# A change to a kernel

A Trainium2 kernel in raw Bass. Each change is traced through the code before it is run; then its result is given, and at the end why.

## The inputs

From the reference program:

~~~python
kernel_name = 'mk_decoder_preln_d2_seqx_r8_96b17c'
~~~

The reference program's inputs, by name, type and shape:

~~~text
x: float32 [4, 512, 128]
ctx_1024: float32 [4, 32, 128]
mask_1xSxS2_ff0: float32 [1, 512, 32]
mask_BxS2_bf0: bool [4, 32]
L0_attn_W_in: float32 [128, 4096]
L0_attn_b_in: float32 [4096]
L0_attn_W_out: float32 [1024, 128]
L0_attn_b_out: float32 [128]
L0_xattn_kernel_q: float32 [1, 1, 128, 128]
L0_xattn_kernel_k: float32 [1, 1, 128, 128]
L0_xattn_kernel_v: float32 [1, 1, 128, 128]
L0_xattn_bias_q: float32 [128]
L0_xattn_bias_k: float32 [128]
L0_xattn_bias_v: float32 [128]
L0_ffn_q_w: float32 [128, 128]
L0_ffn_q_b: float32 [128]
L0_ffn_k_w: float32 [128, 64]
L0_ffn_k_b: float32 [64]
L0_ffn_v_w: float32 [128, 64]
L0_ffn_v_b: float32 [64]
L0_ffn_o_w: float32 [128, 128]
L0_ffn_o_b: float32 [128]
L0_ffn_router_w: float32 [128, 8]
L0_ffn_router_b: float32 [8]
L0_ffn_w1: float32 [8, 128, 256]
L0_ffn_b1: float32 [8, 256]
L0_ffn_w2: float32 [8, 256, 128]
L0_ffn_b2: float32 [8, 128]
L1_attn_wq: float32 [128, 1024]
L1_attn_wk: float32 [128, 1024]
L1_attn_wv: float32 [128, 1024]
L1_attn_wo: float32 [1024, 128]
L1_attn_q_norm_w: float32 [1024]
L1_attn_k_norm_w: float32 [1024]
L1_xattn_Wq: float32 [128, 128]
L1_xattn_bq: float32 [128]
L1_xattn_Wkv: float32 [128, 256]
L1_xattn_bkv: float32 [256]
L1_xattn_Wout: float32 [128, 128]
L1_xattn_bout: float32 [128]
L1_ffn_w_gate: float32 [352, 128]
L1_ffn_w_up: float32 [352, 128]
L1_ffn_w_down: float32 [128, 352]
~~~

## The kernel

This version passes the check below. Parts that the changes do not touch are left out, as marked.

~~~python
from contextlib import ExitStack
import numpy as np
import concourse.bass as bass
from concourse import mybir
P = 128
B = 4
S = 512
QT = S // P
CK = 32
BANK = 512
BANKS = 8
H0, E0 = 16, 64
PAIRS = H0 // 2
UNITS = B * PAIRS
EPS0 = 1e-4
HC, KPH, HDC = 16, 4, 8
# ... lines 17 to 21 left out
NE, FE = 8, 256
# ... lines 23 to 37 left out
def constant_columns():
    cols = {}
    part = np.arange(P)
    cols["ident"] = np.eye(P)
    half = part // E0
# ... lines 43 to 46 left out
    q_part = np.array([0, 0, 1, 0, 2, 1, 0, 0])[term]
    k_part = np.array([0, 1, 0, 2, 0, 1, 0, 0])[term]
# ... lines 49 to 54 stand in the diff
    cols["xhead"] = (part[:, None] // DX == np.arange(HX)[None, :]).astype(np.float32)
    vmask = np.zeros((P, 4, P))
# ... lines 57 to 59 left out
    cols["turn"] = np.tile(np.arange(NE, 0, -1)[None, :], (P, 1))
# ... lines 61 to 70 left out
    at, places = 0, {}
# ... lines 72 to 83 left out
def after_batch(u, units_after):
# ... lines 85 to 91 stand in the diff
    return ("out0b", B - 1) if v >= EARLY else ("out0", v // PAIRS)
def closes(v):
    return v % PAIRS == PAIRS - 1 or v == EARLY - 1
# ... lines 95 to 100 left out
def cross_scores_job(b, pool):
# ... lines 102 to 131 stand in the diff
        if after_batch(u, 3) is not None:
            jobs += ln_job(1, after_batch(u, 3), "A")
# ... lines 134 to 164 left out
def stage_c_jobs():
    jobs = []
# ... lines 167 to 172 left out
    for n in range(CSTEPS + 20):
# ... lines 174 to 185 left out
        if at_window(n, 23) is not None:
            jobs += [(("cA", at_window(n, 23)), 1, [("c_ao", at_window(n, 23) + 1)], "cS")]
        if at_batch(n, 25) is not None:
# ... lines 189 to 200 stand in the diff
            jobs += [(out_key(EARLY), 1, [("x_new", stream_no(0, 3))], "cS")]
        if n == TAIL["turn22"]:
            jobs += ln_job(2, 2, "cP")
# ... lines 204 to 234 left out
    jobs = [(("yt", 0, m), 1, [("xqk", m + 1)]) for m in range(2)]
# ... lines 236 to 259 left out
def stage_e_jobs():
    jobs = [(("eK", 0), 1, [("e_k", 1)])]
# ... lines 262 to 265 left out
    def scores(n):
        return [(("eS", n), 1, [("e_biased", n + 1)])]
# ... lines 268 to 289 left out
def stage_f_jobs():
    jobs = []
    steps = B * QT // 2
    for n in range(steps):
# ... lines 294 to 297 left out
        if n:
# ... lines 299 to 305 stand in the diff
    for key, size, read, *pool in jobs:
        name = pool[0] if pool else "all"
# ... lines 308 to 318 left out
def decoder_kernel(nc, a, out):
    places, n_consts = constant_places()
    placed = place_jobs(psum_jobs())
    with ExitStack() as ctx:
        def sb(name, shape, dt=F32):
            return ctx.enter_context(nc.sbuf_tensor(name, shape, dt))
        sems = {}
        def sem(name):
            if name not in sems:
                sems[name] = ctx.enter_context(nc.semaphore(name))
            return sems[name]
        PS = ctx.enter_context(nc.psum_tensor("PS", [P, BANKS, BANK], F32))
        full_sem = [ctx.enter_context(nc.semaphore(f"bank_full{k}")) for k in range(BANKS)]
        def bank(key):
            k, size = placed[key][:2]
            return PS[:, k, :] if size == 1 else PS[:, k:k + size, :]
        def full(eng, key):
            k, _, value, _ = placed[key]
            eng.wait_ge(full_sem[k], value)
        C = sb("consts_sb", [P, n_consts])
        def const(name):
            at, n = places[name]
            return C[:, at:at + n]
        ident = const("ident")
        identb = sb("identb", [P, P], BF16)
        X = sb("X", [P, B, QT, P])
        Y = sb("Y", [P, B, QT, P])
        XT = sb("XT", [P, B, S])
        STAT = sb("STAT", [P, B, QT, 6])
        MV = sb("MV", [P, B, QT, 2])
        RSTD = sb("RSTD", [P, B, 2, QT])
        BROW = sb("BROW", [64, P])
# ... lines 351 to 356 stand in the diff
        for name, rows in (("L0_xattn_bias_q", 1), ("L0_xattn_bias_k", 1), ("L0_ffn_o_b", 1),
                           ("L0_ffn_b1", 16), ("L1_attn_q_norm_w", 8), ("L1_attn_k_norm_w", 8),
                           ("L1_xattn_bq", 1), ("L1_xattn_bkv", 2)):
# ... lines 360 to 366 stand in the diff
        Bout = sb("Bout", [P, P])
        XK = sb("XK", [P, 3, P])
        BXV = sb("BXV", [P, P])
# ... lines 370 to 379 left out
        W2 = sb("W2", [P, NE, 2, P])
# ... lines 381 to 387 stand in the diff
            t = ARENA[:, at:at + words]
            if dt != F32:
                t = t.bitcast(dt)
            if len(shape) > 1:
                names = "abcd"[:len(shape)]
# ... lines 393 to 412 stand in the diff
        xv, at = carve(at, [P])
        xtmp, at = carve(at, [P])
        LT, at = carve(at, [S])
        WX, at = carve(at, [2, GROUPS, P])
# ... lines 417 to 422 stand in the diff
        RMX, at = carve(at, [QT, 4])
        TMX, at = carve(at, [2, QT, P], BF16)
        RCP, at = carve(at, [QT, 4])
# ... lines 426 to 431 stand in the diff
        VC1, at = carve(15392, [QT, HC, 32])
        VC = [VC0, VC1]
# ... lines 434 to 436 left out
        at = 0
# ... lines 438 to 444 left out
        WQT, at = carve(at, [3, 3 * P])
# ... lines 446 to 453 left out
        CT, at = carve(at, [B, S])
        assert at <= 8192
        ACC, at = carve(8192, [2, S])
# ... lines 457 to 464 stand in the diff
        GM = flat_kvg[:, 2048:2304].rearrange("p (m d) -> p m d", m=2)
        WGU = flat_kvg[:, 2304:2304 + 2 * FI].rearrange("p (i n) -> p i n", i=2)
        WD = Wout[:, 0:3, :]
        QT1, at = carve(0, [HD1, S])
        KT1, at = carve(at, [HD1, S])
        V1, at = carve(at, [4, HD1 * P])
        SM, at = carve(at, [3, HD1, P])
        PT1, at = carve(at, [2, HD1, P])
        YT1, at = carve(at, [HD1, S])
        XQK, at = carve(at, [2, 2, S])
        YM, at = carve(at, [2, QT, P])
        NM1, at = carve(at, [3, HD1])
        SUM1, at = carve(at, [3, HD1])
        RC1, at = carve(at, [3, HD1])
# ... lines 479 to 481 left out
        BM, at = carve(at, [3, HD1, P])
# ... lines 483 to 485 left out
        at = 0
        for name, n in (("q", P), ("k", P), ("v", P), ("out", P), ("bias_v", P), ("bias_out", P)):
# ... lines 488 to 494 stand in the diff
        VX, at = carve(at, [B, 4, P])
        scores_at = at
        KX, at = carve(at, [B, HX, CK])
        QTX, at = carve(at, [B, S])
        SE, at = carve(at, [3, HX, CK])
        PE1, at = carve(at, [5, HX, CK])
        NME, at = carve(at, [2, HX])
        SUE, at = carve(at, [3, HX])
        RCE, at = carve(at, [3, HX])
        PTE, at = carve(at, [2, 4, S])
        OTE, at = carve(at, [2, S])
# ... lines 506 to 512 left out
        at = at2
        YQ, at = carve(at, [2, QT, P])
        XQT, at = carve(at, [B, S])
        SG, at = carve(at, [2, 2, FI])
        HF, at = carve(at, [2, FI])
        HQ, at = carve(at, [2, 2, FI])
        HQT, at = carve(at, [2, 2, 3 * P])
# ... lines 520 to 529 left out
            sem(name)
# ... lines 531 to 539 stand in the diff
        block = ctx.enter_context(nc.Block())
# ... lines 541 to 565 left out
        def tensor_c(pe, begin, done, ln_turn, tail):
# ... lines 567 to 584 left out
            def shifted(n):
                w, i = divmod(n, 8)
                kt, pair = divmod(i, 2)
# ... lines 588 to 721 left out
                    act.wait_ge(sem("h_done"), UNITS)
                if w >= 2:
                    full(act, ("cA", w - 2))
                act.copy(AOS[:, w % 2], bank(("cV4", w))).then_inc(sem("c_aos"), 1)
# ... lines 726 to 731 left out
                    act.activation(PT[m % PT_SLOTS], bank(("cP", m)), ACT.Exp, scale=0.5).then_inc(sem("c_exp"), 1)
# ... lines 733 to 808 left out
                dve.tensor_reduce(NMX[:, w % 2, t, h:h + 1], bank(("cS", n, j)), AX.X, ALU.max,
                                  negate=True).then_inc(sem("c_max"), 1)
# ... lines 811 to 936 left out
                    pool.wait_ge(sem("ln_y"), norm_no(2, b))
# ... lines 938 to 1173 left out
            def scores(n):
                b, t = divmod(n, QT)
                pe.wait_ge(sem("e_q"), b + 1)
                pe.wait_ge(sem("e_kx"), b + 1)
                o = begin(("eS", n))
                done(pe.matmul(o, QTX[:, b, t * P:(t + 1) * P], KX[:, b].rearrange("p h j -> p (h j)"), start=True, stop=True),
                     ("eS", n))
# ... lines 1181 to 1317 left out
        def quantize_y(dve, link, b, last=0):
            dve.wait_ge(sem("ln_y"), norm_no(5, b))
# ... lines 1320 to 1327 left out
                pool.wait_ge(sem("ln_y"), norm_no(4, b))
# ... lines 1329 to 1356 left out
        def quantize(dve, link, scratch, rows, src, n, dst, name, last=0):
# ... lines 1358 to 1363 left out
            A, M, T = (t[r, 0:n] for t in scratch[1:4])
# ... lines 1365 to 1449 left out
        def vector_f(dve, link, normalize):
            def add(n):
# ... lines 1452 to 1465 left out
        def _(sp):
            for b in range(B):
                if b == 1:
                    sp.dma_start(C[:], a["consts"]).then_inc(sem("consts_in"), 16)
                sp.dma_start(X[:, b], a["x"][b].rearrange("(t p) d -> p t d", p=P)).then_inc(sem(f"x_in{b}"), 16)
            b_in = a["L0_attn_b_in"].rearrange("(r e) -> r e", e=E0)
            for half in range(2):
                sp.dma_start(BROW[:, half * 64:half * 64 + 64], b_in).then_inc(sem("rows_in"), 16)
            w_in = a["L0_attn_W_in"].rearrange("d (h k e) -> d k h e", k=4, e=E0)
            for heads, name in ((slice(0, 2), "win_first_in"), (slice(2, H0), "win_in")):
# ... lines 1476 to 1483 stand in the diff
            sp.dma_start(Wout[:], a["L0_attn_W_out"].rearrange("(c p) d -> p c d", p=P)).then_inc(sem("bcast_in"), 16)
            for name in NCOL:
                src = a[name]
                src = src.rearrange("e (c f) -> (e c) f", f=P) if name == "L0_ffn_b1" else src.rearrange("(r f) -> r f", f=P)
                sp.dma_start(NROW[NCOL[name]:NCOL[name] + src.shape[0], :], src).then_inc(sem("cols_in"), 16)
# ... lines 1489 to 1495 left out
            for t, src in ((QW, a["L0_ffn_q_w"]), (KW, a["L0_ffn_k_w"]), (VW, a["L0_ffn_v_w"]), (OW, a["L0_ffn_o_w"]),
# ... lines 1497 to 1500 left out
                sp.dma_start(t[:], src).then_inc(sem("cw_in"), 16)
            sp.wait_ge(sem("row_set"), 2)
            for t in range(6):
                for side, src in enumerate((a["L0_ffn_q_b"].rearrange("(o g j c) -> o g j c", o=1, g=GROUPS, j=4)[:, :, :, 0:KPH],
                                            a["L0_ffn_k_b"].rearrange("(o g j c) -> o g j c", o=1, g=GROUPS, j=4))):
                    for g in range(GROUPS):
# ... lines 1507 to 1512 stand in the diff
            sp.dma_start(MK8[:], a["mask_BxS2_bf0"].rearrange("b s -> (b s)").partition_broadcast(P)
                         ).then_inc(sem("d_weights_in"), 16)
            sp.wait_ge(sem("x_new"), stream_no(0, B - 1))
# ... lines 1516 to 1534 left out
        def _(pe):
            order = iter(placed)
            def begin(key):
                assert next(order) == key, key
                for name, value in placed[key][3].items():
                    pe.wait_ge(sem(name), value)
                return bank(key)
            def done(mm, key):
                mm.then_inc(full_sem[placed[key][0]], 1)
# ... lines 1544 to 1548 left out
            def ln_turn(k, b):
                pe.wait_ge(sem("ln_y"), norm_no(k, b))
# ... lines 1551 to 1599 stand in the diff
                                   start=True, stop=True)
                done(mm, ("RS", u))
            def out_piece(v):
                p = v % PAIRS
                opens = p == 0 or v == EARLY
                pe.wait_ge(sem("h_done"), v + 1)
# ... lines 1606 to 1636 left out
                pe.wait_ge(sem("xw_in"), 16 * 9)
# ... lines 1638 to 1648 left out
                ln_turn(0, b)
# ... lines 1650 to 1671 stand in the diff
                    out_piece(u - 2)
# ... lines 1673 to 1687 left out
                    turn_biases(pe, begin, done)
# ... lines 1689 to 1700 stand in the diff
                    out_piece(UNITS - 2)
                    out_piece(UNITS - 1)
# ... lines 1703 to 1719 left out
        def _(act):
            def rstd(k, b, eps="eps_ln"):
                act.wait_ge(sem("ln_stats"), norm_no(k, b))
                act.activation(RSTD[:, b, 0], MV[:, b, :, 1], ACT.Ln, bias=const(eps)).then_inc(sem("ln_log"), 1)
                act.wait_ge(sem("ln_log"), norm_no(k, b))
                act.activation(RSTD[:, b, 1], RSTD[:, b, 0], ACT.Exp, scale=-0.5).then_inc(sem("ln_rstd"), 1)
# ... lines 1726 to 1766 stand in the diff
                act.activation(xqT, bank(("xq", b)), ACT.Relu, bias=BN[:, c:c + 1]).then_inc(sem("xq_sb"), 1)
            def cross_scores_out(b):
                full(act, ("xs", b))
                r = slice(b * CK, (b + 1) * CK)
                act.activation(LT[r, :], bank(("xs", b))[r, :], ACT.Relu,
                               scale=float(1 / np.sqrt(P))).then_inc(sem("xs_relu"), 1)
            act.wait_ge(sem("consts_in"), 16)
            act.preload_act_table_set("natural_log_exp_and_others")
            for b in range(B):
# ... lines 1776 to 1783 stand in the diff
                weights(u)
# ... lines 1785 to 1803 left out
                    act.wait_ge(sem("bias_cols"), 2)
# ... lines 1805 to 1808 left out
            def tail(n):
# ... lines 1810 to 1822 left out
                    rstd(2, 3)
# ... lines 1824 to 1830 stand in the diff
            scalar_f(act, rstd)
        @block.vector
        def _(dve):
            steps = [0]
            def link(ins):
                steps[0] += 1
                ins.then_inc(sem("dve_chain"), 1)
                dve.wait_ge(sem("dve_chain"), steps[0])
            def stats(k, b):
# ... lines 1840 to 1843 left out
                for t in range(QT):
                    ins = dve.bn_stats(STAT[:, b, t, :], X[:, b, t, :])
                link(ins)
                for t in range(QT):
                    ins = dve.bn_aggr(MV[:, b, t, :], STAT[:, b, t, :])
                ins.then_inc(sem("ln_stats"), 1)
            def normalize(k, b):
                dve.wait_ge(sem("ln_rstd"), norm_no(k, b))
                dve.wait_ge(sem("ln_stats"), norm_no(k, b))
                for t in range(QT):
                    ins = dve.tensor_scalar(Y[:, b, t, :], X[:, b, t, :], MV[:, b, t, 0:1],
                                            RSTD[:, b, 1, t:t + 1], ALU.subtract, ALU.mult)
                ins.then_inc(sem("ln_y"), 1)
            def layernorm(k):
                for b in range(B):
                    stats(k, b)
# ... lines 1860 to 1889 stand in the diff
                if u >= 3:
                    dve.wait_ge(sem("gr"), u - 2)
                dve.tensor_scalar(GA[:, u % 3, :], bank(("G", u)), BGP[:, p:p + 1], None, ALU.add
                                  ).then_inc(sem("g_sb"), 1)
            def key_norms(u):
                full(dve, ("k2", u))
# ... lines 1896 to 1906 stand in the diff
                dve.wait_ge(sem("gr"), u + 1)
                b, p = divmod(u, PAIRS)
                if u >= 3 and closes(u - 3):
                    full(dve, out_key(u - 3))
                elif u >= 3:
                    dve.wait_ge(sem("out_piece"), open_pieces(u - 3))
                dve.tensor_tensor(HT[:, u % 3, :], bank(("PV", u)), GR, ALU.mult).then_inc(sem("h_done"), 1)
# ... lines 1914 to 1930 left out
            dve.tensor_copy(identb[:], ident).then_inc(sem("identb_ready"), 1)
            full(dve, ("tb", 0))
            dve.tensor_copy(BT0[:], bank(("tb", 0))[:, 0:64]).then_inc(sem("bias_cols"), 1)
            dve.wait_ge(sem("bias_cols"), 1)
            kinds = BT0[:].rearrange("p (q h k) -> p h k q", h=2, k=4)
# ... lines 1936 to 1964 stand in the diff
                        dve.wait_ge(sem("x_biased"), B)
                    add_to_stream(0, b, ("out0", b))
# ... lines 1967 to 1978 left out
                if u == 6:
                    full(dve, ("xv", 0))
                    dve.tensor_tensor(xtmp, bank(("xv", 0))[:, 0:P], BXV[:], ALU.add).then_inc(sem("xv_sum"), 1)
                    dve.wait_ge(sem("xv_sum"), 1)
                    dve.tensor_scalar(xv, xtmp, 0.0, None, ALU.max).then_inc(sem("xv_sb"), 1)
                if u == 28:
# ... lines 1985 to 1992 stand in the diff
                    gated(UNITS - 1)
                if n == TAIL["add2"]:
# ... lines 1995 to 2014 left out
        def _(pool):
            pool.memset(QKROW[:], 0.0).then_inc(sem("row_set"), 1)
            pool.wait_ge(sem("row_set"), 1)
# ... lines 2018 to 2040 stand in the diff
                pool.tensor_tensor(X[:, b], X[:, b], Bout[:].unsqueeze(1).to_broadcast([P, QT, P]),
                                   ALU.add).then_inc(sem("x_biased"), 1)
# ... lines 2043 to 2055 stand in the diff
            pool_c(pool)
# ... lines 2057 to 2075 left out
~~~

## The check

Each version is built for the chip and then run in the instruction-level simulator with its race detector on. The run must end, and the outputs must be finite and agree with the reference within bounds. A version can fail by a data race, a semaphore race, a deadlock, NaN or inf, wrong values, a read of memory that it has not written, or a refusal by the build. The simulator fills memory that was never written with NaN and refuses most reads of bytes that still belong to an earlier tile.

## Change 1, to the kernel above

~~~diff
--- before.py
+++ after.py
@@ -49,6 +49,10 @@
     for name, which in (("q", q_part), ("k", k_part)):
         cols[f"{name}_drops_high"] = (which >= 1).astype(np.float32)[:, None]
         cols[f"{name}_drops_mid"] = (which == 2).astype(np.float32)[:, None]
+    piece = part % 32
+    cols["piece_drops_high"] = (piece >= 1).astype(np.float32)[:, None]
+    cols["piece_drops_mid"] = (piece == 2).astype(np.float32)[:, None]
+    cols["is_piece"] = (piece < 3).astype(np.float32)[:, None]
     cols["eps_w"] = np.full((P, 1), EPS0)
     cols["eps_ln"] = np.full((P, 1), 1e-5)
     cols["eps_rms"] = np.full((P, 1), 1e-6)
@@ -85,7 +89,7 @@
     b, p = divmod(u - units_after - 1, PAIRS)
     return b - 1 if p == 0 and 1 <= b < B else None
 EARLY = UNITS - 2
-TAIL = {"scores2": 1, "values0": 2, "gated30": 6, "sums31": 9, "logits2": 12, "gated31": 13, "out2": 14, "add2": 15,
+TAIL = {"sums30": 1, "scores2": 1, "values0": 2, "inverse30": 3, "gated30": 6, "inverse31": 11, "sums31": 9, "logits2": 12, "gated31": 13, "out2": 14, "add2": 15,
         "pieces": 15, "rstd22": 16, "add3": 16, "rstd13": 18, "normal22": 18, "turn22": 19, "normal13": 20, "turn13": 21,
         "queries3": 24, "scores3": 27, "logits3": 30, "out3": 33, "add33": 34, "rstd23": 35, "normal23": 37, "turn23": 38}
 def out_key(v):
@@ -102,30 +106,43 @@
     return [(("xs", b), 1, [("xs_relu", b + 1)], pool)]
 def cross_out_job(b, pool):
     return [(("xo", b), 1, [("x_new", stream_no(1, b))], pool)]
-def weighted_values_job(u, pool, sums_pool):
-    return [(("PV", u), 1, [("h_done", u + 1)], pool), (("RS", u), 1, [("rs_log", u + 1)], sums_pool)]
+def weighted_values_job(u, pool):
+    return [(("PV", u), 1, [("h_done", u + 1)], pool)]
+def row_sums_job(u, pool):
+    return [(("RS", u), 1, [("rs_inv", u + 1)], pool)]
+def ahead(u):
+    return [v for v in ((1, 2) if u == 0 else (u + 2,)) if v < UNITS]
 def psum_jobs():
     jobs = []
     for b in range(B):
         jobs += ln_job(0, b, "A")
     jobs += [(("tb", 0), 1, [("bias_cols", 1)], "A")]
-    def project_keys(u):
-        return [(("K", u), 1, [("k_sb", 2 * u + 2)], "A"), (("V", u), 1, [("v_sb", u + 1)], "A")]
-    def project_queries(u):
-        return [(("QA", u), 1, [("mq_scaled", 2 * u + 1), ("mq_squared", 2 * u + 1)], "A"),
-                (("QB", u), 1, [("mq_scaled", 2 * u + 2), ("mq_squared", 2 * u + 2)], "A"),
-                (("G", u), 1, [("g_sb", u + 1)], "A")]
+    def project_pair(u):
+        return [(("K", u), 1, [("k_sb", u + 1)], "A"), (("Q", u), 1, [("mq_scaled", u + 1), ("qsq", u + 1)], "A")]
+    def project_values_and_gates(u):
+        return [(("V", u), 1, [("v_sb", u + 1)], "A"), (("G", u), 1, [("g_sb", u + 1)], "A")]
+    def query_norms(u):
+        return [(("q2", u), 1, [("q2_sb", u + 1)], "A")]
     def key_norms(u):
         return [(("k2", u), 1, [("k2_sb", u + 1)], "A")]
-    jobs += project_keys(0) + project_queries(0) + key_norms(0)
+    def scores(u, half):
+        return [(("S", u, c), 1, [("guarded", 8 * u + c + 1)], "A") for c in range(4 * half, 4 * half + 4)]
+    jobs += project_pair(0) + project_values_and_gates(0) + query_norms(0) + key_norms(0)
     for u in range(UNITS):
-        jobs += [(("S", u, c), 1, [("guarded", 8 * u + c + 1)], "A") for c in range(8)]
+        jobs += scores(u, 0)
+        if u >= 2:
+            jobs += row_sums_job(u - 2, "A")
+        jobs += scores(u, 1)
+        if u == 0:
+            jobs += project_pair(1) + query_norms(1) + key_norms(1)
+        if u + 2 < UNITS:
+            jobs += project_pair(u + 2)
         if u + 1 < UNITS:
-            jobs += project_keys(u + 1)
+            jobs += project_values_and_gates(u + 1)
         if u >= 1:
-            jobs += weighted_values_job(u - 1, "A", "A") if u + 1 < UNITS else weighted_values_job(u - 1, "cV4", "cP")
-        if u + 1 < UNITS:
-            jobs += project_queries(u + 1) + key_norms(u + 1)
+            jobs += weighted_values_job(u - 1, "PV" if u + 1 < UNITS else "cV4")
+        if u + 2 < UNITS:
+            jobs += query_norms(u + 2) + key_norms(u + 2)
         if u >= 2 and (u - 2) % PAIRS == 0:
             b = (u - 2) // PAIRS
             jobs += [(("out0", b), 1, [("x_new", stream_no(0, b))] if b < B - 1 else [("x_part", 1)], "out0")]
@@ -189,12 +206,14 @@
             jobs += [(("cT", at_batch(n, 25)), 1, [("c_aot", at_batch(n, 25) + 1)], "cP")]
         if at_batch(n, 27) is not None:
             jobs += [(("cO", at_batch(n, 27)), 1, [("c_mla", at_batch(n, 27) + 1)], "cP")]
+        if n == TAIL["sums30"]:
+            jobs += row_sums_job(UNITS - 2, "cP")
         if n == TAIL["scores2"]:
             jobs += cross_scores_job(2, "cP")
         if n == TAIL["values0"]:
             jobs += values_of(0)
         if n == TAIL["sums31"]:
-            jobs += weighted_values_job(UNITS - 1, "cV4", "cP")
+            jobs += weighted_values_job(UNITS - 1, "cV4") + row_sums_job(UNITS - 1, "cP")
         if n == TAIL["out2"]:
             jobs += cross_out_job(2, "cS")
         if n == TAIL["pieces"]:
@@ -299,7 +318,7 @@
             jobs += [(("fD", n - 1), 1, [("x_final", n)])]
         jobs += [(("fT", n), 2, [("f_ht", n + 1)])]
     return jobs + [(("fD", steps - 1), 1, [("x_final", steps)])]
-POOLS = {"all": range(BANKS), "A": range(0, 7), "out0": range(7, 8), "cS": range(0, 3), "cV4": range(3, 4), "cP": range(4, 8)}
+POOLS = {"all": range(BANKS), "A": range(0, 6), "PV": range(6, 7), "out0": range(7, 8), "cS": range(0, 3), "cV4": range(3, 4), "cP": range(4, 8)}
 def place_jobs(jobs):
     at = {name: 0 for name in POOLS}
     fulls, user, placed = [0] * BANKS, [[]] * BANKS, {}
@@ -351,6 +370,9 @@
         NROW = sb("NROW", [64, P])
         BT0 = sb("BT0", [P, 64])
         BGP = sb("BGP", [P, PAIRS])
+        BQP = sb("BQP", [P, PAIRS])
+        BKP = sb("BKP", [P, PAIRS])
+        PIECES = sb("PIECES", [P, P], BF16)
         BN = sb("BN", [P, 64])
         NCOL = {}
         n = 0
@@ -360,7 +382,7 @@
             NCOL[name] = n
             n += rows
         N_COLS = n
-        WQ = sb("WQ", [P, H0, 2, E0])
+        WQ = sb("WQ", [P, 2, H0, E0])
         WKVG = sb("WKVG", [P, 3, H0, E0])
         Wout = sb("Wout", [P, PAIRS, P])
         BV = sb("BV", [P, H0, E0])
@@ -381,7 +403,7 @@
         B2 = sb("B2", [NE, P])
         QKROW = sb("QKROW", [1, 2 * GROUPS, P])
         BQK = sb("BQK", [P, 2 * GROUPS])
-        ARENA = sb("ARENA", [P, 30900])
+        ARENA = sb("ARENA", [P, 31412])
         def carve(at, shape, dt=F32):
             n = int(np.prod(shape))
             words = n if dt == F32 else n // 2
@@ -393,20 +415,19 @@
                 t = t.rearrange(f"p ({' '.join(names)}) -> p {' '.join(names)}",
                                 **{c: s for c, s in zip(names, shape)})
             return t, at + words
-        D, at = carve(0, [2, 2, QT, S])
+        D, at = carve(0, [2, QT, 2, S])
         MQ, at = carve(at, [2, S])
         SK, at = carve(at, [2, S])
         KSQ, at = carve(at, [S])
         VA, at = carve(at, [3, QT, P])
         GA, at = carve(at, [3, S])
-        LR, at = carve(at, [S])
+        QX, at = carve(at, [S])
         RR, at = carve(at, [S])
         GR, at = carve(at, [S])
         K2, at = carve(at, [2, QT, 2])
         WPAIR, at = carve(at, [2, S])
         WSUM, at = carve(at, [2, 2, S])
         HT, at = carve(at, [3, S])
-        MSK = sb("MSK", [P, QT, P])
         MT, at = carve(at, [S])
         xqT, at = carve(at, [S])
         xkT, at = carve(at, [P])
@@ -417,6 +438,7 @@
         V32, at = carve(at, [2, S])
         HI, at = carve(at, [2, S], BF16)
         R1, at = carve(at, [2, S])
+        MSK = R1[:, 0].rearrange("p (t d) -> p t d", t=QT)
         MID, at = carve(at, [2, S], BF16)
         STK, at = carve(at, [4, 2, S], BF16)
         NMX, at = carve(at, [2, QT, 4])
@@ -426,6 +448,9 @@
         VC0, at = carve(at, [QT, HC, 32])
         PT = [carve(k, [2, S])[0] for k in (0, 1024, 2048, 3072, 8192, 9216, 4096, 5120, 6144, 7168, 10240, 11264)]
         assert len(PT) == PT_SLOTS
+        STKQ, at = carve(30900, [2, S], BF16)
+        QSQ = Y[:, B - 1].rearrange("p t d -> p (t d)")
+        assert at <= 31412
         AOS, at = carve(12288, [2, S])
         AOT, at = carve(at, [S])
         AOTOK, at = carve(at, [2, QT, HC * KPH])
@@ -457,8 +482,11 @@
         TMP, at = carve(at, [2, S])
         H1, at = carve(at, [2, 2, S])
         assert at <= 12288
-        flat_q = WQ[:].rearrange("p h a e -> p (h a e)")
+        flat_q = WQ[:].rearrange("p a h e -> p (a h e)")
         flat_kvg = WKVG[:].rearrange("p k h e -> p (k h e)")
+        R1Q = flat_q[:, 1024:1536]
+        HIQ = flat_q[:, 1536:1792].bitcast(BF16)
+        MIDQ = flat_q[:, 1792:2048].bitcast(BF16)
         WQK1 = [flat_q[:, 0:1024], flat_q[:, 1024:2048]]
         WV1 = flat_kvg[:, 0:1024]
         WO1 = flat_kvg[:, 1024:2048].rearrange("p (h d) -> p h d", h=HD1)
@@ -488,7 +516,7 @@
             EW[name] = flat_w1[:, at:at + n]
             at += n
         MK8 = sb("MK8", [P, B * CK], U8)
-        MB = sb("MB", [P, B, CK])
+        MB = BXV[:].rearrange("p (b c) -> p b c", b=B)
         KTX, at = carve(0, [B, CK])
         CT4, at = carve(at, [B, 4 * CK])
         V4, at = carve(at, [B, P])
@@ -531,9 +559,9 @@
         for b in range(B):
             sem(f"x_in{b}")
         for name in ("bv_in", "cols_in", "win_first_in", "out_done", "consts_in", "win_in", "rows_in",
-                     "bcast_in", "xw_in", "identb_ready", "bias_cols", "ln_stats", "ln_log", "ln_rstd", "ln_y",
+                     "bcast_in", "xw_in", "identb_ready", "pieces_set", "bias_cols", "ln_stats", "ln_log", "ln_rstd", "ln_y",
                      "xt_ready", "dve_chain", "mq_scaled", "mq_squared", "k_sb", "ksq", "v_sb", "g_sb",
-                     "k2_sb", "guarded", "rooted", "logged", "w_ready", "w_paired", "w_summed", "rs_log",
+                     "qsq", "q2_sb", "q_high", "q_rest", "q_mid", "q_stack", "k2_sb", "guarded", "rooted", "logged", "w_ready", "w_paired", "w_summed",
                      "rs_inv", "gr", "h_done", "x_biased", "x_new", "mask_sb", "xk_sb", "xv_sum", "xv_sb",
                      "xq_sb", "xs_relu", "logits"):
             sem(name)
@@ -1476,8 +1504,7 @@
                 if name == "win_in":
                     sp.dma_start(BV[:], a["L0_attn_b_in"].rearrange("(h k e) -> h k e", k=4, e=E0)[:, 2, :]
                                  .partition_broadcast(P)).then_inc(sem("bv_in"), 16)
-                for half in range(2):
-                    sp.dma_start(WQ[:, heads, half, :], w_in[:, 0, heads]).then_inc(sem(name), 16)
+                sp.dma_start(WQ[:, 0, heads], w_in[:, 0, heads]).then_inc(sem(name), 16)
                 for kind in range(3):
                     sp.dma_start(WKVG[:, kind, heads], w_in[:, kind + 1, heads]).then_inc(sem(name), 16)
             sp.dma_start(Bout[:], a["L0_attn_b_out"].partition_broadcast(P)).then_inc(sem("bcast_in"), 16)
@@ -1507,6 +1534,7 @@
                         dst = QKROW[:, side * GROUPS + g, :].rearrange("o (j r) -> o j r", j=4)[:, :, t * KPH:(t + 1) * KPH]
                         sp.dma_start(dst, src[:, g]).then_inc(sem("expand_rows_in"), 16)
             sp.wait_ge(sem("g_sb"), UNITS)
+            sp.wait_ge(sem("q_stack"), UNITS)
             for t, src in ((WQK1[0], a["L1_attn_wq"]), (WQK1[1], a["L1_attn_wk"]), (WV1, a["L1_attn_wv"]),
                            (WO1, a["L1_attn_wo"].rearrange("(h p) d -> p h d", p=P))):
                 sp.dma_start(t, src).then_inc(sem("d_weights_in"), 16)
@@ -1551,49 +1579,60 @@
                 transposes(("ln", k, b), Y[:, b])
             def wpair(p, kind):
                 return WKVG[:, kind, 2 * p:2 * p + 2, :].rearrange("p h e -> p (h e)")
-            def project_keys(u):
+            def project_pair(u):
                 b, p = divmod(u, PAIRS)
                 o = begin(("K", u))
                 done(pe.matmul(o, wpair(p, 0), XT[:, b], start=True, stop=True), ("K", u))
+                o = begin(("Q", u))
+                w = WQ[:, 0, 2 * p:2 * p + 2, :].rearrange("p h e -> p (h e)")
+                done(pe.matmul(o, w, XT[:, b], start=True, stop=True), ("Q", u))
+            def project_values_and_gates(u):
+                b, p = divmod(u, PAIRS)
                 o = begin(("V", u))
                 for kt in range(QT):
                     mm = pe.matmul(o[:, kt * P:(kt + 1) * P], XT[:, b, kt * P:(kt + 1) * P], wpair(p, 1),
                                    start=True, stop=True)
                 done(mm, ("V", u))
-            def project_queries(u):
-                b, p = divmod(u, PAIRS)
-                for hd, key in ((0, "QA"), (1, "QB")):
-                    o = begin((key, u))
-                    w = WQ[:, 2 * p + hd].rearrange("p a e -> p (a e)")
-                    done(pe.matmul(o, w, XT[:, b], start=True, stop=True), (key, u))
                 o = begin(("G", u))
                 done(pe.matmul(o, wpair(p, 2), XT[:, b], start=True, stop=True), ("G", u))
+            def query_norms(u):
+                pe.wait_ge(sem("qsq"), u + 1)
+                o = begin(("q2", u))
+                done(pe.matmul(o, const("pairsum"), QSQ, start=True, stop=True), ("q2", u))
             def key_norms(u):
+                pe.wait_ge(sem("ksq"), u + 1)
                 o = begin(("k2", u))
-                pe.wait_ge(sem("ksq"), 2 * u + 2)
                 for kt in range(QT):
                     mm = pe.matmul(o[:, kt * P:(kt + 1) * P], KSQ[:, kt * P:(kt + 1) * P], const("pairsum"),
                                    start=True, stop=True)
                 done(mm, ("k2", u))
-            def scores(u):
-                pe.wait_ge(sem("mq_scaled"), 2 * u + 2)
-                pe.wait_ge(sem("mq_squared"), 2 * u + 2)
-                pe.wait_ge(sem("k_sb"), 2 * u + 2)
-                for c in range(8):
-                    hd, kt = divmod(c, QT)
-                    o = begin(("S", u, c))
-                    done(pe.matmul(o, SK[:, hd, kt * P:(kt + 1) * P], MQ[:, hd, :], start=True, stop=True),
+            def scores(u, half):
+                if half == 0:
+                    pe.wait_ge(sem("q_stack"), u + 1)
+                    pe.wait_ge(sem("mq_scaled"), u + 1)
+                    pe.wait_ge(sem("k_sb"), u + 1)
+                banks = {}
+                for c in range(4 * half, 4 * half + 4):
+                    g = slice(32 * (2 * (c % 2) + c // 2 % 2), 32 * (2 * (c % 2) + c // 2 % 2) + 32)
+                    banks[c] = begin(("S", u, c))
+                    pe.matmul(banks[c], PIECES[g, :], STKQ[g, u % 2, :], start=True, stop=False)
+                for c in range(4 * half, 4 * half + 4):
+                    kt, hd = divmod(c, 2)
+                    r = slice(64 * hd, 64 * hd + 64)
+                    done(pe.matmul(banks[c], SK[r, u % 2, kt * P:(kt + 1) * P], MQ[r, u % 2, :], start=False, stop=True),
                          ("S", u, c))
             def weighted_values(u):
-                pe.wait_ge(sem("w_ready"), 2 * u + 2)
                 pe.wait_ge(sem("v_sb"), u + 1)
                 o = begin(("PV", u))
                 for kt in range(QT):
+                    if kt % 2 == 0:
+                        pe.wait_ge(sem("w_ready"), 2 * u + kt // 2 + 1)
                     for hd in range(2):
                         mm = pe.matmul(o[hd * 64:hd * 64 + 64, :], VA[:, u % 3, kt, hd * 64:hd * 64 + 64],
-                                       D[:, u % 2, hd, kt, :], start=kt == 0, stop=kt == QT - 1)
+                                       D[:, u % 2, kt, hd, :], start=kt == 0, stop=kt == QT - 1)
                 done(mm, ("PV", u))
-                pe.wait_ge(sem("w_summed"), 2 * u + 2)
+            def row_sums(u):
+                pe.wait_ge(sem("w_summed"), u + 1)
                 o = begin(("RS", u))
                 for hd in range(2):
                     mm = pe.matmul(o[hd * 64:hd * 64 + 64, :], const("ones")[:, 0:64], WSUM[:, u % 2, hd, :],
@@ -1650,22 +1689,32 @@
             pe.wait_ge(sem("rows_in"), 16 * 2)
             o = begin(("tb", 0))
             done(pe.transpose(o[:, 0:64], BROW[:], ident[0:64, 0:64]), ("tb", 0))
-            pe.wait_ge(sem("win_first_in"), 16 * 5)
+            pe.wait_ge(sem("win_first_in"), 16 * 4)
             pe.wait_ge(sem("xt_ready"), 1)
-            project_keys(0)
-            project_queries(0)
+            project_pair(0)
+            project_values_and_gates(0)
+            query_norms(0)
             key_norms(0)
+            pe.wait_ge(sem("pieces_set"), 1)
             for u in range(UNITS):
-                scores(u)
+                scores(u, 0)
+                if u >= 2:
+                    row_sums(u - 2)
+                scores(u, 1)
                 if u == 0:
-                    pe.wait_ge(sem("win_in"), 16 * 5)
+                    pe.wait_ge(sem("win_in"), 16 * 4)
+                    project_pair(1)
+                    query_norms(1)
+                    key_norms(1)
+                if u + 2 < UNITS:
+                    project_pair(u + 2)
                 if u + 1 < UNITS:
-                    project_keys(u + 1)
+                    project_values_and_gates(u + 1)
                 if u >= 1:
                     weighted_values(u - 1)
-                if u + 1 < UNITS:
-                    project_queries(u + 1)
-                    key_norms(u + 1)
+                if u + 2 < UNITS:
+                    query_norms(u + 2)
+                    key_norms(u + 2)
                 if u == 2:
                     pe.wait_ge(sem("bcast_in"), 32)
                 if u >= 2:
@@ -1689,12 +1738,15 @@
                 if u in (29, 30):
                     prepare_heads(pe, begin, done, u - 29)
             def tail(n):
+                if n == TAIL["sums30"]:
+                    row_sums(UNITS - 2)
                 if n == TAIL["scores2"]:
                     cross_scores(2)
                 if n == TAIL["values0"]:
                     project_values(pe, begin, done, 0)
                 if n == TAIL["sums31"]:
                     weighted_values(UNITS - 1)
+                    row_sums(UNITS - 1)
                 if n == TAIL["out2"]:
                     cross_out(2)
                 if n == TAIL["pieces"]:
@@ -1726,41 +1778,19 @@
             def xt_out(k, b):
                 full(act, ("ln", k, b))
                 act.copy(XT[:, b], bank(("ln", k, b))).then_inc(sem("xt_ready"), 1)
-            def squares(u):
-                p = u % PAIRS
-                for hd, key in ((0, "QA"), (1, "QB")):
-                    full(act, (key, u))
-                    r = slice(64, 128) if hd == 0 else slice(0, 64)
-                    c = 4 * (2 * p + hd)
-                    act.activation(MQ[r, hd, :], bank((key, u))[r, :], ACT.Square,
-                                   bias=BT0[r, c:c + 1]).then_inc(sem("mq_squared"), 1)
-            def root(u, hd):
-                act.wait_ge(sem("guarded"), 8 * u + 4 * hd + 4)
-                d = D[:, u % 2, hd].rearrange("p k q -> p (k q)")
-                act.activation(d, d, ACT.Sqrt).then_inc(sem("rooted"), 1)
+            def chunk(u, half):
+                return D[:, u % 2, 2 * half:2 * half + 2].rearrange("p k h q -> p (k h q)")
+            def root(u, half):
+                act.wait_ge(sem("guarded"), 8 * u + 4 * half + 4)
+                act.activation(chunk(u, half), chunk(u, half), ACT.Sqrt).then_inc(sem("rooted"), 1)
             def weights(u):
                 act.preload_act_table_set("natural_log_exp_and_others")
-                for hd in range(2):
-                    d = D[:, u % 2, hd].rearrange("p k q -> p (k q)")
-                    act.wait_ge(sem("rooted"), 2 * u + hd + 1)
-                    act.activation(d, d, ACT.Ln, bias=const("eps_w")).then_inc(sem("logged"), 1)
-                    if hd == 0 and u >= 1:
-                        row_sums(u - 1)
-                    if hd == 0 and u + 1 < UNITS:
-                        squares(u + 1)
-                for hd in range(2):
-                    d = D[:, u % 2, hd].rearrange("p k q -> p (k q)")
-                    act.wait_ge(sem("logged"), 2 * u + hd + 1)
-                    act.activation(d, d, ACT.Exp, scale=-2.0).then_inc(sem("w_ready"), 1)
-            def row_sums(u):
-                full(act, ("RS", u))
-                if u >= 1:
-                    act.wait_ge(sem("rs_inv"), u)
-                act.activation(LR, bank(("RS", u)), ACT.Ln, bias=const("eps_w")).then_inc(sem("rs_log"), 1)
-                act.wait_ge(sem("rs_log"), u + 1)
-                if u >= 1:
-                    act.wait_ge(sem("gr"), u)
-                act.activation(RR, LR, ACT.Exp, scale=-1.0).then_inc(sem("rs_inv"), 1)
+                for half in range(2):
+                    act.wait_ge(sem("rooted"), 2 * u + half + 1)
+                    act.activation(chunk(u, half), chunk(u, half), ACT.Ln, bias=const("eps_w")).then_inc(sem("logged"), 1)
+                for half in range(2):
+                    act.wait_ge(sem("logged"), 2 * u + half + 1)
+                    act.activation(chunk(u, half), chunk(u, half), ACT.Exp, scale=-2.0).then_inc(sem("w_ready"), 1)
             def cross_queries_out(b):
                 full(act, ("xq", b))
                 c = NCOL["L0_xattn_bias_q"]
@@ -1776,8 +1806,6 @@
                 rstd(0, b)
             for b in range(B):
                 xt_out(0, b)
-            act.wait_ge(sem("bias_cols"), 1)
-            squares(0)
             for u in range(UNITS):
                 root(u, 0)
                 root(u, 1)
@@ -1824,7 +1852,6 @@
                 if n == TAIL["turn23"]:
                     xt_out(2, 3)
             cross_scores_out(2)
-            row_sums(UNITS - 1)
             scalar_c(act, rstd, xt_out, tail)
             scalar_d(act, rstd, xt_out)
             scalar_e(act, rstd, xt_out)
@@ -1860,30 +1887,35 @@
                     if b:
                         normalize(k, b - 1)
                 normalize(k, B - 1)
-            def evacuate_keys(u):
+            def evacuate_pair(u):
                 p = u % PAIRS
                 full(dve, ("K", u))
-                for hd in range(2):
-                    r = slice(hd * 64, hd * 64 + 64)
-                    c = 4 * (2 * p + hd) + 1
-                    dve.tensor_scalar(SK[r, hd, :], bank(("K", u))[r, :], BT0[r, c:c + 1], None,
-                                      ALU.add).then_inc(sem("k_sb"), 1)
-                dve.wait_ge(sem("k_sb"), 2 * u + 2)
-                for hd in range(2):
-                    r = slice(hd * 64, hd * 64 + 64)
-                    dve.tensor_tensor(KSQ[r, :], SK[r, hd, :], SK[r, hd, :], ALU.mult).then_inc(sem("ksq"), 1)
+                dve.tensor_scalar(SK[:, u % 2, :], bank(("K", u)), BKP[:, p:p + 1], None, ALU.add
+                                  ).then_inc(sem("k_sb"), 1)
+                full(dve, ("Q", u))
+                dve.tensor_scalar(MQ[:, u % 2, :], bank(("Q", u)), BQP[:, p:p + 1], -2.0, ALU.add, ALU.mult
+                                  ).then_inc(sem("mq_scaled"), 1)
+                dve.wait_ge(sem("k_sb"), u + 1)
+                dve.tensor_tensor(KSQ, SK[:, u % 2, :], SK[:, u % 2, :], ALU.mult).then_inc(sem("ksq"), 1)
+                dve.wait_ge(sem("mq_scaled"), u + 1)
+                dve.scalar_tensor_tensor(out=QSQ, in0=bank(("Q", u)), scalar=BQP[:, p:p + 1], in1=MQ[:, u % 2, :],
+                                         op0=ALU.add, op1=ALU.mult).then_inc(sem("qsq"), 1)
+            def evacuate_values(u):
+                p = u % PAIRS
                 full(dve, ("V", u))
                 dve.tensor_tensor(VA[:, u % 3], bank(("V", u)).rearrange("p (k e) -> p k e", k=QT),
                                   BV[:, 2 * p:2 * p + 2, :].rearrange("p h e -> p (h e)").unsqueeze(1)
                                   .to_broadcast([P, QT, P]), ALU.add).then_inc(sem("v_sb"), 1)
-            def evacuate_queries(u):
-                p = u % PAIRS
-                for hd, key in ((0, "QA"), (1, "QB")):
-                    full(dve, (key, u))
-                    r = slice(hd * 64, hd * 64 + 64)
-                    c = 4 * (2 * p + hd)
-                    dve.tensor_scalar(MQ[r, hd, :], bank((key, u))[r, :], BT0[r, c:c + 1], -2.0,
-                                      ALU.add, ALU.mult).then_inc(sem("mq_scaled"), 1)
+            def query_norms(u):
+                full(dve, ("q2", u))
+                if u:
+                    dve.wait_ge(sem("q_rest"), u)
+                dve.tensor_scalar(QX, bank(("q2", u)), -0.5, None, ALU.mult).then_inc(sem("q2_sb"), 1)
+            def inverse(u):
+                full(dve, ("RS", u))
+                if u >= 1:
+                    dve.wait_ge(sem("gr"), u)
+                dve.reciprocal(RR, bank(("RS", u))).then_inc(sem("rs_inv"), 1)
             def evacuate_gates(u):
                 p = u % PAIRS
                 full(dve, ("G", u))
@@ -1896,11 +1928,14 @@
                 dve.tensor_copy(K2[:, u % 2], bank(("k2", u)).rearrange("p (k h e) -> p k h e", k=QT, h=2)[:, :, :, 0]
                                 ).then_inc(sem("k2_sb"), 1)
             def guard(u, c):
-                hd, kt = divmod(c, QT)
+                kt, hd = divmod(c, 2)
                 if c == 0:
                     dve.wait_ge(sem("k2_sb"), u + 1)
+                    if u >= 2:
+                        full(dve, ("PV", u - 2))
+                        dve.wait_ge(sem("w_paired"), 2 * (u - 2) + 2)
                 full(dve, ("S", u, c))
-                dve.tensor_scalar(D[:, u % 2, hd, kt, :], bank(("S", u, c)), K2[:, u % 2, kt, hd:hd + 1], 1e-30,
+                dve.tensor_scalar(D[:, u % 2, kt, hd, :], bank(("S", u, c)), K2[:, u % 2, kt, hd:hd + 1], 1e-30,
                                   ALU.add, ALU.max).then_inc(sem("guarded"), 1)
             def gated(u):
                 full(dve, ("PV", u))
@@ -1936,29 +1971,38 @@
             for hd in range(2):
                 r = slice(hd * 64, hd * 64 + 64)
                 dve.tensor_copy(BGP[r, :], kinds[r, hd, 3, :])
-            dve.memset(SK[64:128, 0, :], 1.0)
-            dve.memset(SK[0:64, 1, :], 1.0)
-            dve.wait_ge(sem("bias_cols"), 1)
+                dve.tensor_copy(BKP[r, :], kinds[r, hd, 1, :])
+                ins = dve.tensor_copy(BQP[r, :], kinds[r, hd, 0, :])
+            link(ins)
+            dve.tensor_scalar(PIECES[:], const("ones"), const("is_piece"), None, ALU.mult).then_inc(sem("pieces_set"), 1)
+            full(dve, ("ln", 0, B - 1))
+            evacuate_pair(0)
             dve.wait_ge(sem("bv_in"), 16)
-            evacuate_keys(0)
-            evacuate_queries(0)
+            evacuate_values(0)
             evacuate_gates(0)
+            query_norms(0)
             key_norms(0)
             for u in range(UNITS):
                 for c in range(4):
-                    if c == 0 and u >= 2:
-                        full(dve, ("RS", u - 2))
                     guard(u, c)
+                if u >= 2:
+                    inverse(u - 2)
                 for c in range(4, 8):
                     guard(u, c)
+                if u >= 2:
+                    gated(u - 2)
+                if u == 0:
+                    evacuate_pair(1)
+                    query_norms(1)
+                    key_norms(1)
+                if u + 2 < UNITS:
+                    evacuate_pair(u + 2)
                 if u + 1 < UNITS:
-                    evacuate_keys(u + 1)
-                    evacuate_queries(u + 1)
-                if 1 <= u < UNITS - 1:
-                    gated(u - 1)
-                if u + 1 < UNITS:
+                    evacuate_values(u + 1)
                     evacuate_gates(u + 1)
-                    key_norms(u + 1)
+                if u + 2 < UNITS:
+                    query_norms(u + 2)
+                    key_norms(u + 2)
                 if after_batch(u, 0) is not None:
                     b = after_batch(u, 0)
                     if b == 0:
@@ -1985,8 +2029,12 @@
                     expand_weights(dve, link)
             add_to_stream(0, B - 1, ("out0", B - 1), "x_part")
             def tail(n):
+                if n == TAIL["inverse30"]:
+                    inverse(UNITS - 2)
                 if n == TAIL["gated30"]:
                     gated(UNITS - 2)
+                if n == TAIL["inverse31"]:
+                    inverse(UNITS - 1)
                 if n == TAIL["logits2"]:
                     cross_logits(2)
                 if n == TAIL["gated31"]:
@@ -2018,23 +2066,39 @@
             pool.memset(QKROW[:, GROUPS:].rearrange("o g (j r) -> o (g j) r", r=32)[:, :, 24:27], 1.0
                         ).then_inc(sem("row_set"), 1)
             def sum_weights(u):
-                for hd in range(2):
-                    n = 2 * u + hd
-                    pool.wait_ge(sem("w_ready"), n + 1)
-                    if n:
-                        pool.wait_ge(sem("w_summed"), n)
-                    pool.tensor_tensor(WPAIR, D[:, u % 2, hd, 0:2], D[:, u % 2, hd, 2:4], ALU.add
-                                       ).then_inc(sem("w_paired"), 1)
-                    pool.wait_ge(sem("w_paired"), n + 1)
-                    if u >= 2:
-                        full(pool, ("RS", u - 2))
-                    pool.tensor_tensor(WSUM[:, u % 2, hd], WPAIR[:, 0], WPAIR[:, 1], ALU.add).then_inc(sem("w_summed"), 1)
+                pool.wait_ge(sem("w_ready"), 2 * u + 1)
+                if u >= 2:
+                    full(pool, ("RS", u - 2))
+                pool.tensor_tensor(WSUM[:, u % 2], D[:, u % 2, 0], D[:, u % 2, 1], ALU.add).then_inc(sem("w_paired"), 1)
+                pool.wait_ge(sem("w_ready"), 2 * u + 2)
+                if u:
+                    pool.wait_ge(sem("w_summed"), u)
+                pool.tensor_tensor(WPAIR, D[:, u % 2, 2], D[:, u % 2, 3], ALU.add).then_inc(sem("w_paired"), 1)
+                pool.wait_ge(sem("w_paired"), 2 * u + 2)
+                pool.scalar_tensor_tensor(out=WSUM[:, u % 2], in0=WSUM[:, u % 2], scalar=EPS0 / P, in1=WPAIR,
+                                          op0=ALU.add, op1=ALU.add).then_inc(sem("w_summed"), 1)
+            def split_norms(u):
+                pool.wait_ge(sem("q2_sb"), u + 1)
+                if u:
+                    pool.wait_ge(sem("q_rest"), u)
+                pool.tensor_scalar(HIQ, QX, const("piece_drops_high"), 0.0, ALU.mult, ALU.add).then_inc(sem("q_high"), 1)
+                pool.wait_ge(sem("q_high"), u + 1)
+                if u:
+                    pool.wait_ge(sem("q_stack"), u)
+                pool.tensor_tensor(R1Q, QX, HIQ, ALU.subtract).then_inc(sem("q_rest"), 1)
+                pool.wait_ge(sem("q_rest"), u + 1)
+                pool.tensor_scalar(MIDQ, R1Q, const("piece_drops_mid"), 0.0, ALU.mult, ALU.add).then_inc(sem("q_mid"), 1)
+                pool.wait_ge(sem("q_mid"), u + 1)
+                if u >= 2:
+                    full(pool, ("S", u - 2, 7))
+                pool.tensor_tensor(STKQ[:, u % 2], R1Q, MIDQ, ALU.subtract).then_inc(sem("q_stack"), 1)
             def scale_gates(u):
                 pool.wait_ge(sem("rs_inv"), u + 1)
                 pool.wait_ge(sem("g_sb"), u + 1)
                 if u >= 1:
                     pool.wait_ge(sem("h_done"), u)
                 pool.tensor_tensor(GR, GA[:, u % 3, :], RR, ALU.mult).then_inc(sem("gr"), 1)
+            split_norms(0)
             pool.wait_ge(sem("bcast_in"), 32)
             for b in range(B):
                 pool.wait_ge(sem("ln_y"), b + 1)
@@ -2043,13 +2107,15 @@
             pool.wait_ge(sem("x_biased"), B)
             for t in (WX, VC0, TMX):
                 pool.memset(t, 0.0).then_inc(sem("c_init"), 1)
+            for u in range(1, 3):
+                split_norms(u)
             for u in range(UNITS):
-                if u >= 1:
-                    scale_gates(u - 1)
                 sum_weights(u)
+                if u + 3 < UNITS:
+                    split_norms(u + 3)
+                scale_gates(u)
                 if u in (29, 30):
                     stack(pool, u - 29)
-            scale_gates(UNITS - 1)
             full(pool, ("RS", UNITS - 1))
             for t in (VC1, AOT):
                 pool.memset(t, 0.0).then_inc(sem("c_init"), 1)
~~~

### Trace

1. Hunks in order.
- Constants `piece_drops_high`, `piece_drops_mid`, `is_piece`.
- `TAIL` gains `sums30`, `inverse30`, `inverse31`. Jobs are split into `K`/`Q`, `V`/`G`, `q2`, `k2`, two score halves, `PV` and `RS`.
- Pool A becomes banks 0-5 and `PV` becomes bank 6.
- New SBUF: `BQP`, `BKP`, `PIECES`, `STKQ`. `WQ` is reordered. `D` is reordered to [slot, kt, hd, q]. `QX` takes the place of `LR`.
- Aliases: `MSK` on `R1[:, 0]`, `MB` on `BXV`, `QSQ` on `Y[:, 3]`, and `R1Q`/`HIQ`/`MIDQ` on the upper half of `WQ`.
- Semaphores `qsq`, `q2_sb`, `q_high`, `q_rest`, `q_mid`, `q_stack`, `pieces_set` are added and `rs_log` is removed. DMA counts go from 5 to 4.
- TensorE, ScalarE, VectorE and GpSimd loops are reordered. ScalarE loses `squares` and `row_sums`.

2. Space. Arena +512 words, `MSK` -512, `BQP`+`BKP` +16, `PIECES` +64, `MB` -128, constants +3: net -45 words, or 180 bytes fewer per partition. `STKQ` is 2*512/2 = 512 words, from 30900 to 31412, which meets the assert. `HIQ` and `MIDQ` are 256 words each, so 512 bf16, and end at 2048. All fit.

3. DMA counts. Each head group now has one query DMA and three `WKVG` DMAs, 4 in all, matching `16 * 4`. The reload of `flat_q` waits `g_sb` 32 and `q_stack` 32. G(31) follows Q(31) on TensorE, and `q_stack` is the last access of the split scratch, so the reload is ordered.

4. Job order. TensorE begins K0 Q0 V0 G0 q2 k2, then S0-3, RS(u-2), S4-7, for u=0 K1 Q1 q2 k2, then K,Q(u+2), V,G(u+1), PV(u-1), q2,k2(u+2). `psum_jobs` lists the same. At u=31, PV(30) takes `cV4`. RS(30) comes at n=1 before `scores2` in both places, and PV(31) then RS(31) at n=9. The assert in `begin` is met in these lines.

5. Do six banks deadlock? A middle trip has 15 jobs in A. S4 takes the bank of the previous k2, S5-S7 those of S0-S2, K that of S3, Q that of RS, V, G, q2 and k2 those of S4-S7. VectorE guards S0-3, runs `inverse(u-2)`, guards S4-7, then `gated(u-2)` and `evacuate_pair(u+2)`. Every reader precedes, on its own queue, anything needing the new occupant. PV(u-1) waits `h_done` u-1, from `gated(u-2)`, which needs only RS(u-2), issued earlier. No cycle.

6. GpSimd order. `sum_weights(u)`, `split_norms(u+3)`, `scale_gates(u)`. The split needs `q2_sb` u+4, made in VectorE trip u+1, and S(u+1,7). Neither needs `scale_gates(u)`. `scale_gates(u)` needs `inverse(u)` in trip u+2, whose scores need `q_stack` u+3, given by GpSimd trip u-1. At the start `split_norms(0)` precedes the bias adds, and splits 1 and 2 precede the loop, so VectorE's wait for `q_rest` 2 in `query_norms(2)` is met. At the end `inverse(30)` at n=3 and `inverse(31)` at n=11 follow RS at n=1 and n=9. `stack(pool, 1)` now follows `scale_gates(30)`; its consumers are left out.

7. Buffers by parity. `evacuate_pair(u+2)` overwrites `SK[:, u % 2]` and `MQ[:, u % 2]` after guard(u,7) waited S(u,7). `QSQ` and `KSQ` are overwritten only after `full` of q2 and k2. `QX` waits `q_rest`. `STKQ` waits S(u-2,7). `VA[(u+1)%3]` was last read by PV(u-2), awaited in guard(u,0). `D[u%2]` waits PV(u-2) and `w_paired` 2(u-2)+2, covering both GpSimd reads. `WSUM` waits RS(u-2), `WPAIR` waits `w_summed`.

8. Does `QSQ` destroy `Y[:, 3]`? `full(dve, ("ln", 0, B - 1))` precedes the first write. `normalize` for batch 3 comes again only in the tail, after the last q2.

9. Is XT ready for batches 1 to 3, now that `mq_squared` waits are gone? Ln jobs take banks 0-3, tb 4, K0 5, then Q0 0, V0 1, G0 2, q2(0) 3. If the ln jobs' readers are the `xt_ready` counts (`ln_job` is left out), q2(0) waits for the fourth. Also bank 3 can only be reused after its ScalarE read. Q(8), at u=6, comes far later.

10. Arithmetic. MQ = -2q, QSQ = q(-2q), q2 times -0.5 gives q². Piece row 0 of each 32 keeps QX and stores its bf16 high part. Row 1 stores the middle part, row 2 the remainder. `PIECES` is one on those three rows. Chunks c=0,1,2,3 use partitions 0, 64, 32, 96, inside head c%2, which agrees with `divmod(c, 2)`. The group opens with `start=True` on the pieces and adds -2qk. The guard adds k². The sum offset EPS0/P over 128 partitions gives EPS0.

11. TensorE legality. Start partitions 0/32/64/96 are allowed as row positions by the Trainium skill's TensorE page. Its PSUM page warns of different row tiles writing one bank together. Each chunk's two matmuls use rows of the same 64-row half, whose row groups overlap, and concurrent pieces go to different banks. No conflict follows. `reciprocal` and the q² product run on VectorE with one PSUM tensor input. GpSimd's new operands are all SBUF.

12. The removed `row_sums(31)` held ScalarE until RS(31) before `scalar_c`. Can an exp into `PT` now overwrite `D` early? `PT` slots 0-3 lie on D slot 0 (u=30), and slots 6-9 on D slot 1 (u=31). PV(30) precedes the tail, and RS(30) at n=1 waits GpSimd's sums. Exp m follows cP(m) on TensorE, which needs row maxima over the eight steps of a window, hence after n=1. cP(6) would follow n=9 if the pieces go one per step. That schedule is left out. `AOS`, on `GA`, still waits `h_done` 32.

13. `MSK` on `R1[:, 0]`: `MT` of [P, S] with one `mask_sb` suggests a single early conversion, before `stack` at u=29. Its lines are left out. `BXV` is read at u=6, and `MB` belongs to a later stage.

14. Startup. `link(ins)` follows the `BKP`/`BQP` copies before use, and `pieces_set` precedes the first scores.

15. Forecast: no printed line yields a fault. The riskiest new access is the exp into `PT` over `D` without ScalarE's old wait. It is closed by `full(act, ("cP", m))` behind `row_sums(UNITS - 2)` and `row_sums(UNITS - 1)`, subject to the unseen step schedule. A race there is the main remaining risk.

Verdict before the run: it passes the check (chance of passing: 73 in 100).

### Result

The version was refused by the build.

~~~text
ValueError: I-11910: Engine Pool is invalid for TensorScalarPtr instruction. Must be DVE. A scalar_tensor_tensor runs only on the Vector engine (DVE), and the compiler refuses the program. Use nc.vector.scalar_tensor_tensor
  line 2139, in kernel: decoder_kernel(nc, aps, result)
  line 2062, in decoder_kernel: @block.gpsimd
  line 2113, in _: sum_weights(u)
  line 2078, in sum_weights: pool.scalar_tensor_tensor(out=WSUM[:, u % 2], in0=WSUM[:, u % 2], scalar=EPS0 / P, in1=WPAIR,
~~~

## Trying a fix

The message says that a `scalar_tensor_tensor` was issued from Pool and that this instruction runs only on the Vector engine. The line is the last one of `sum_weights`, which the change added: `pool.scalar_tensor_tensor(out=WSUM[:, u % 2], ..., scalar=EPS0 / P, ...)`. It joins the two pair sums and also adds EPS0/P, which the matmul with `ones` over 128 partitions turns into EPS0. The old `row_sums` had supplied that term as the `eps_w` bias of its Ln. A repair can join the sums with an instruction Pool accepts and still has to add EPS0 before the reciprocal. `tensor_tensor` on Pool does the first. The second fits in `inverse` on VectorE, with a wait between the add and the reciprocal that reads it; Pool keeps its counts. The other printed `scalar_tensor_tensor`, for `QSQ`, is already on `dve`.

~~~diff
--- before.py
+++ after.py
@@ -1916,5 +1916,6 @@
                 if u >= 1:
                     dve.wait_ge(sem("gr"), u)
-                dve.reciprocal(RR, bank(("RS", u))).then_inc(sem("rs_inv"), 1)
+                link(dve.tensor_scalar(RR, bank(("RS", u)), EPS0, None, ALU.add))
+                dve.reciprocal(RR, RR).then_inc(sem("rs_inv"), 1)
             def evacuate_gates(u):
                 p = u % PAIRS
@@ -2076,6 +2077,5 @@
                 pool.tensor_tensor(WPAIR, D[:, u % 2, 2], D[:, u % 2, 3], ALU.add).then_inc(sem("w_paired"), 1)
                 pool.wait_ge(sem("w_paired"), 2 * u + 2)
-                pool.scalar_tensor_tensor(out=WSUM[:, u % 2], in0=WSUM[:, u % 2], scalar=EPS0 / P, in1=WPAIR,
-                                          op0=ALU.add, op1=ALU.add).then_inc(sem("w_summed"), 1)
+                pool.tensor_tensor(WSUM[:, u % 2], WSUM[:, u % 2], WPAIR, ALU.add).then_inc(sem("w_summed"), 1)
             def split_norms(u):
                 pool.wait_ge(sem("q2_sb"), u + 1)
~~~

Pool now issues only a `tensor_tensor` there, a form it already uses. The reciprocal sees the row sum plus EPS0, as before. `link` orders the write of `RR` before its in-place read, and the PSUM read ends before `rs_inv` frees the bank. `w_summed`, `w_paired` and `rs_inv` keep their counts; `dve_chain` gains 32, followed by `steps`. The remaining risk is a fault hidden behind the refusal, most likely in the aliases or the tail's unseen schedule. Chance of passing: 72 in 100.

The patched version deadlocked.

~~~text
DeadlockException: Deadlock detected!
simulate(): machine quiescent with 48 timeline(s) still parked — deadlock:
  core 0 I-12642: parked on SemWait { wait: SyncWait { sync_type: semaphore, id: 229, ant_name: Some("rs_inv"), wait_mode: sem_ge_imm, wait_value: Some(30), wait_reg: None }, receive_overhead_ns: 8 }
  core 0 I-13152: parked on DeviceAcquire { device: Engine { engine: Activation, component: WAIT_STAGE }, role: OTHER, parts: DeviceParts { mask: 65535, mode: 0 } }
  core 0 I-154: parked on SemWait { wait: SyncWait { sync_type: semaphore, id: 233, ant_name: Some("x_new"), wait_mode: sem_ge_imm, wait_value: Some(7), wait_reg: None }, receive_overhead_ns: 0 }
  core 0 I-2456: parked on DeviceAcquire { device: Engine { engine: PE, component: WAIT_STAGE }, role: OTHER, parts: DeviceParts { mask: 65535, mode: 0 } }
[cut]
~~~

### A second try, on top of the first

The first fault is gone: the build accepts the kernel, and a deadlock that the refusal hid now shows. The printed entry names `rs_inv` 30, which is the wait of `scale_gates(29)` on GpSimd; the message is cut. `rs_inv` 30 comes from `inverse(29)` in VectorE trip 31, after RS(29) in TensorE trip 31. The change moved `scale_gates(u)` into trip u, ahead of `stack(pool, u - 29)`, so `stack(pool, 0)` waits for trip 31. Before, only `scale_gates(28)` preceded it. Most likely the stage C preparation in trip 30, `prepare_heads(..., 1)` or its readers, needs that first stack, so RS(29) is never issued. `stack(pool, 1)` sits likewise behind `scale_gates(30)`, whose inverse is in the tail. A repair can put both stacks before the `scale_gates` of their trip; neither needs its product as far as printed.

~~~diff
--- before.py
+++ after.py
@@ -2114,7 +2114,7 @@
                 if u + 3 < UNITS:
                     split_norms(u + 3)
-                scale_gates(u)
                 if u in (29, 30):
                     stack(pool, u - 29)
+                scale_gates(u)
             full(pool, ("RS", UNITS - 1))
             for t in (VC1, AOT):
~~~

`stack(pool, 0)` now follows `scale_gates(28)`, which the run passed, and `stack(pool, 1)` follows `scale_gates(29)`, which needs only trip 31. Every semaphore count stays. The risks are left-out waits: `stack(pool, 1)` could still be wanted before `inverse(29)`, or stage C could want GpSimd before `inverse(31)` at n=11. A race in `PT` over `D` or in the new aliases could also appear once the tail runs. Chance of passing: 66 in 100.

The patched version passed the check.

The run confirms the two patches together: it passed the check, and was not run on a chip. `EPS0` survives on VectorE, at the price of one more instruction and one more wait in `inverse`. Both stacks now come before that trip's `scale_gates`, so that product is issued after them. Which stage C wait needed the first stack was a guess at left-out lines, and no run tested the move of `stack(pool, 1)` alone.

## Why change 1 failed

The deciding rule comes from the build's message: `scalar_tensor_tensor` is accepted only on the Vector engine. The removed GpSimd lines in `sum_weights` kept to `tensor_tensor`, and the offset was the bias of a ScalarE activation, so the rule was never met. Waits, counts and data play no part in it.

The deadlock has a second rule: on an in-order queue, a wait put ahead of an instruction delays all that depends on that instruction. The old loop ran `scale_gates(u - 1)` first in trip u, so each stack had one product fewer ahead of it. The run with only the first patch stopped before `rs_inv` reached 30, the count that `inverse(29)` gives. With both stacks moved ahead, the same kernel passes, which bears out that the order on GpSimd closed the cycle. The waiting instruction inside the stage C preparation is not printed.

Both patches cure their faults for the check.

On a chip. The build refuses this version, so no program exists and nothing reaches a chip.

The trace in hindsight. Step 11 stopped short. It says "GpSimd's new operands are all SBUF", which tests the memory of the operands and never asks whether the engine accepts the instruction. Step 10 had worked out the arithmetic of the same line, which says nothing about legality. The clue was in the diff: the other new `scalar_tensor_tensor`, for `QSQ`, is issued as `dve.scalar_tensor_tensor`.

Step 6 listed the new GpSimd order but looked only at `stack(pool, 1)` behind `scale_gates(30)`, and stopped at "its consumers are left out". It did not mention `stack(pool, 0)`, which the change put behind `scale_gates(29)` and so behind VectorE trip 31. Step 5's "No cycle" covered the banks of pool A and not this order. Its claim that `gated(u-2)` "needs only RS(u-2)" was false: `gated` also waits for PV(u-2) and for `gr` u-1, which `scale_gates(u-2)` gives on GpSimd, so the order of that queue belongs in the argument.

Step 15's "no printed line yields a fault" was therefore false: the refused line is printed. Its main risk, an early exp into `PT` over `D`, was not borne out: the patched version also leaves `row_sums` out of ScalarE and passes.

To carry over. When a change moves arithmetic to GpSimd or fuses two operations there, check the instruction itself against the engine as well as the operand memory: by this build's message, `scalar_tensor_tensor` is accepted only on the Vector engine. When it also reorders a queue, follow the last trips too, and ask of each instruction that now stands behind a new wait who needs it first.
